# A change to a kernel

A Trainium2 kernel in Tile for eight cores. Each change is traced through the code before it is run; then its result is given, and at the end why.

## The reference

~~~python
import numpy as np
import jax
import jax.numpy as jnp
def _softmax(x, axis=-1):
    return jax.nn.softmax(x, axis=axis)
def _gelu(x):
    return jax.nn.gelu(x, approximate=True)
def _silu(x):
    return jax.nn.silu(x)
def _sigmoid(x):
    return jax.nn.sigmoid(x)
def _layernorm(x, axis=-1, eps=1e-05):
    m = jnp.mean(x, axis=axis, keepdims=True)
    v = jnp.var(x, axis=axis, keepdims=True)
    return (x - m) / jnp.sqrt(v + eps)
def _scatter_add(tgt, idx, src, axis=0):
    return tgt.at[idx].add(src)
def _segment_sum(src, seg, n):
    return jax.ops.segment_sum(src, seg, n)
kernel_name = 'mk_cond_resid_d1_seqx_r2_7e819d'
def setup_float32(seed: int=0):
    np.random.seed(seed)
    _w = jnp.asarray
    def _rec_inputs():
        import jax
        import jax.numpy as jnp
        _rk = jax.random.key(0)
        x = -0.000125 + 0.9999 * jax.random.normal(jax.random.fold_in(_rk, 1), (8, 512, 512), jnp.float32)
        _lenS = 512 - jax.random.randint(jax.random.fold_in(_rk, 7), (8,), 0, max(1, 512 // 4) + 1, jnp.int32)
        _lenS2 = 512 - jax.random.randint(jax.random.fold_in(_rk, 8), (8,), 0, max(1, 512 // 4) + 1, jnp.int32)
        cond_1024 = -0.00493535 + 1.00056 * jax.random.normal(jax.random.fold_in(_rk, 11), (8, 512), jnp.float32)
        return (x, cond_1024)
    x, cond_1024 = _rec_inputs()
    def _L0_cond_setup():
        import jax, jax.numpy as jnp
        import numpy as np
        import math
        N, T, D, H = (64, 256, 512, 512)
        def lstm_forward(x, h0, Wx, Wh, b):
            Hd = h0.shape[1]
            xW = jnp.einsum('ntd,dg->ntg', x, Wx) + b
            c0 = jnp.zeros_like(h0)
            def step(carry, xw_t):
                prev_h, prev_c = carry
                a = xw_t + prev_h @ Wh
                i = jax.nn.sigmoid(a[:, :Hd])
                f = jax.nn.sigmoid(a[:, Hd:2 * Hd])
                o = jax.nn.sigmoid(a[:, 2 * Hd:3 * Hd])
                g = jnp.tanh(a[:, 3 * Hd:])
                next_c = f * prev_c + i * g
                next_h = o * jnp.tanh(next_c)
                return ((next_h, next_c), next_h)
            (_, _), hs = jax.lax.scan(step, (h0, c0), jnp.swapaxes(xW, 0, 1))
            return jnp.swapaxes(hs, 0, 1)
        key = jax.random.key(0)
        k1, k2, k3, k4 = jax.random.split(key, 4)
        x = jax.random.normal(k1, (N, T, D), dtype=jnp.float32)
        h0 = jax.random.normal(k2, (N, H), dtype=jnp.float32)
        Wx = jax.random.normal(k3, (D, 4 * H), dtype=jnp.float32) / math.sqrt(D)
        Wh = jax.random.normal(k4, (H, 4 * H), dtype=jnp.float32) / math.sqrt(H)
        b = jnp.zeros((4 * H,), dtype=jnp.float32)
        return {'x': x, 'h0': h0, 'Wx': Wx, 'Wh': Wh, 'b': b}
    _L0_cond_all = _L0_cond_setup()
    _L0_cond_in = {k: v for k, v in _L0_cond_all.items() if k in ('Wx', 'Wh', 'b')}
    del _L0_cond_all
    return {'x': x, 'cond_1024': cond_1024, 'L0_cond_Wx': _L0_cond_in['Wx'], 'L0_cond_Wh': _L0_cond_in['Wh'], 'L0_cond_b': _L0_cond_in['b']}
def reference_float32(x, cond_1024, L0_cond_Wx, L0_cond_Wh, L0_cond_b):
    import jax
    import jax.numpy as jnp
    def _L0_cond_ref(x, h0, Wx, Wh, b):
        import jax, jax.numpy as jnp
        import numpy as np
        import math
        N, T, D, H = (64, 256, 512, 512)
        def lstm_forward(x, h0, Wx, Wh, b):
            Hd = h0.shape[1]
            xW = jnp.einsum('ntd,dg->ntg', x, Wx) + b
            c0 = jnp.zeros_like(h0)
            def step(carry, xw_t):
                prev_h, prev_c = carry
                a = xw_t + prev_h @ Wh
                i = jax.nn.sigmoid(a[:, :Hd])
                f = jax.nn.sigmoid(a[:, Hd:2 * Hd])
                o = jax.nn.sigmoid(a[:, 2 * Hd:3 * Hd])
                g = jnp.tanh(a[:, 3 * Hd:])
                next_c = f * prev_c + i * g
                next_h = o * jnp.tanh(next_c)
                return ((next_h, next_c), next_h)
            (_, _), hs = jax.lax.scan(step, (h0, c0), jnp.swapaxes(xW, 0, 1))
            return jnp.swapaxes(hs, 0, 1)
        return lstm_forward(x, h0, Wx, Wh, b)
    x = x + _L0_cond_ref(x, cond_1024, L0_cond_Wx, L0_cond_Wh, L0_cond_b)
    return x
_drawn_inputs = setup_float32
def setup_float32(seed=0):
    import zlib
    import numpy as np
    out = dict(_drawn_inputs(seed))
    spreads = {'L0_cond_b': (0.0, 0.1)}
    factors = {}
    for name, (base, spread) in spreads.items():
        noise = np.random.default_rng([zlib.crc32(name.encode()), seed]).standard_normal(out[name].shape)
        drawn = base * np.exp(spread * noise) if base else spread * noise
        out[name] = jnp.asarray(drawn.astype(out[name].dtype))
    for name, factor in factors.items():
        out[name] = (out[name] * factor).astype(out[name].dtype)
    return out
def setup_inputs():
    return {k: jnp.asarray(v).astype(jnp.bfloat16) for k, v in setup_float32(0).items()}
def reference(**inputs):
    out = reference_float32(**{k: v.astype(jnp.float32) for k, v in inputs.items()})
    return jax.tree.map(lambda v: v.astype(jnp.bfloat16), out)
~~~

## The kernel

This version passes the check below.

~~~python
import concourse.bass as bass
import concourse.tile as tile
from concourse import mybir
BF = mybir.dt.bfloat16
F32 = mybir.dt.float32
I32 = mybir.dt.int32
AF = mybir.ActivationFunctionType
OP = mybir.AluOpType
AX = mybir.AxisListType
ET = mybir.EngineType
N, T, D, H = 8, 512, 512, 512
W = 18
L = 11
S = 45
K = W + L
NJ = 47
GROUPS = ((0,), (1,), (2, 3))
THR = 2.0 ** -6
assert K - 1 + L * (S - 1) == T
def input_shard_spec():
    return {}
def sequential(tc, ins, out):
    nc = tc.nc
    x, cond, Wx, Wh, b = (ins[k] for k in ("x", "cond_1024", "L0_cond_Wx", "L0_cond_Wh", "L0_cond_b"))
    B = 8
    with (
        tc.sbuf_pool(name="sq", bufs=1) as const,
        tc.sbuf_pool(name="sqw", bufs=2) as work,
        tc.psum_pool(name="sqp", bufs=1) as psp,
    ):
        wx = const.tile([128, 4, 2048], BF, name="swx")
        wh = const.tile([128, 4, 2048], BF, name="swh")
        nc.sync.dma_start(out=wx[:], in_=Wx[:, :].rearrange("(k p) c -> p k c", p=128))
        nc.scalar.dma_start(out=wh[:], in_=Wh[:, :].rearrange("(k p) c -> p k c", p=128))
        brow = const.tile([16, 128], BF, name="sbrow")
        nc.sync.dma_start(out=brow[:], in_=b[:].rearrange("(t p) -> t p", p=128))
        crow = const.tile([N, 512], BF, name="scrow")
        nc.scalar.dma_start(out=crow[:], in_=cond[:, :])
        ident = const.tile([128, 128], BF, name="sid")
        nc.gpsimd.memset(ident[:], 0.0)
        nc.gpsimd.affine_select(out=ident[:], in_=ident[:], compare_op=OP.not_equal, fill=1.0,
                                base=0, pattern=[[-1, 128]], channel_multiplier=1)
        pt = psp.tile([128, 4, 64], BF, name="spt")
        nc.tensor.transpose(pt[:, 0, 0:16], brow[:], ident[0:16, 0:16])
        bT = const.tile([128, 16], F32, name="sbT")
        nc.vector.tensor_copy(bT[:], pt[:, 0, 0:16])
        h = const.tile([128, 4, N], BF, name="sh")
        c = const.tile([128, 4, N], F32, name="sc")
        pt = psp.tile([128, 4, 64], BF, name="spt")
        for k in range(4):
            nc.tensor.transpose(pt[:, k, 0:N], crow[:, k * 128 : k * 128 + 128], ident[0:N, 0:N])
        nc.vector.tensor_copy(h[:], pt[:, :, 0:N])
        nc.vector.memset(c[:], 0.0)
        with tc.For_i(0, T, B) as t0:
            xr = work.tile([N * B, D], BF, name="sxr")
            for n in range(N):
                (nc.scalar if n % 2 else nc.sync).dma_start(
                    out=xr[n * B : n * B + B, :], in_=x[n : n + 1, bass.ds(t0, B), :].rearrange("n t d -> (n t) d"))
            pt = psp.tile([128, 4, 64], BF, name="spt")
            for k in range(4):
                nc.tensor.transpose(pt[:, k, :], xr[:, k * 128 : k * 128 + 128], ident[0:64, 0:64])
            xT = work.tile([128, 4, 64], BF, name="sxT")
            nc.vector.tensor_copy(xT[:], pt[:])
            xw = work.tile([128, 16, N, B], F32, name="sxw")
            for r in range(2):
                ps = psp.tile([128, 8, 64], F32, name="spx")
                for u in range(8):
                    o = (r * 8 + u) * 128
                    for k in range(4):
                        nc.tensor.matmul(ps[:, u, :], wx[:, k, o : o + 128], xT[:, k, :], start=(k == 0), stop=(k == 3))
                nc.vector.tensor_tensor(xw[:, r * 8 : r * 8 + 8].rearrange("p u n t -> p u (n t)"), ps[:],
                                        bT[:, r * 8 : r * 8 + 8].unsqueeze(2).to_broadcast([128, 8, 64]), OP.add)
            ys = work.tile([128, 4, N, B], BF, name="sys")
            for t in range(B):
                ps = psp.tile([128, 16, N], F32, name="sps")
                for u in range(16):
                    for k in range(4):
                        nc.tensor.matmul(ps[:, u, :], wh[:, k, u * 128 : u * 128 + 128], h[:, k, :],
                                         start=(k == 0), stop=(k == 3))
                ga = work.tile([128, 16, N], F32, name="sga")
                nc.vector.tensor_tensor(ga[:], ps[:], xw[:, :, :, t], OP.add)
                gs = work.tile([128, 16, N], F32, name="sgs")
                nc.scalar.activation(gs[:, 0:12], ga[:, 0:12], AF.Sigmoid)
                nc.scalar.activation(gs[:, 12:16], ga[:, 12:16], AF.Tanh)
                nc.vector.tensor_tensor(c[:], gs[:, 4:8], c[:], OP.mult)
                ig = work.tile([128, 4, N], F32, name="sig")
                nc.vector.tensor_tensor(ig[:], gs[:, 0:4], gs[:, 12:16], OP.mult)
                nc.vector.tensor_tensor(c[:], c[:], ig[:], OP.add)
                th = work.tile([128, 4, N], F32, name="sth")
                nc.scalar.activation(th[:], c[:], AF.Tanh)
                nc.vector.tensor_tensor(h[:], gs[:, 8:12], th[:], OP.mult)
                nc.gpsimd.tensor_copy(ys[:, :, :, t], h[:])
            py = psp.tile([64, 4, 128], F32, name="spy")
            for k in range(4):
                nc.tensor.matmul(py[:, k, :], ys[:, k].rearrange("p n t -> p (n t)"), ident[:], start=True, stop=True)
            yo = work.tile([64, D], BF, name="syo")
            nc.vector.tensor_tensor(yo[:], py[:].rearrange("p k d -> p (k d)"), xr[:], OP.add)
            for n in range(N):
                (nc.scalar if n % 2 else nc.sync).dma_start(
                    out=out[n : n + 1, bass.ds(t0, B), :].rearrange("n t d -> (n t) d"), in_=yo[n * B : n * B + B, :])
def kernel(tc, ins, outs):
    nc = tc.nc
    x, cond, Wx, Wh, b = (ins[k] for k in ("x", "cond_1024", "L0_cond_Wx", "L0_cond_Wh", "L0_cond_b"))
    out = outs[0]
    pid = nc.partition_id()
    with (
        tc.sbuf_pool(name="const", bufs=1) as const,
        tc.sbuf_pool(name="work", bufs=2) as work,
        tc.psum_pool(name="pg", bufs=1) as pg,
        tc.psum_pool(name="pt", bufs=1) as ptp,
        tc.psum_pool(name="pp", bufs=2) as pp,
    ):
        wx = [const.tile([128, 4, 512], BF, name=f"wx{q}") for q in range(4)]
        wh = [const.tile([128, 2048], BF, name=f"wh{k}") for k in range(4)]
        xa = const.tile([NJ, 1, D], BF, name="xa")
        xb = const.tile([NJ, 10, D], BF, name="xb")
        xe = const.tile([W - 1, D], BF, name="xe")
        xT = [const.tile([128, 4, NJ], BF, name=f"xT{f}") for f in range(L)]
        xw = [const.tile([128, 16, NJ], BF, name=f"xw{f}") for f in range(L)]
        def xn(f):
            return xa[:, 0, :] if f == 10 else xb[:, f, :]
        def nrow(f):
            return 47 if f <= 5 else 46
        xs = x[bass.ds(pid, 1), :, :].rearrange("o t d -> (o t) d")
        xv = xs[0:506, :].rearrange("(j f) d -> j f d", f=L)
        for lo, hi in ((0, 32), (32, 46)):
            nc.sync.dma_start(out=xa[lo:hi], in_=xv[lo:hi, 10:11, :])
        brow = const.tile([16, 128], BF, name="brow")
        nc.scalar.dma_start(out=brow[:], in_=b[:].rearrange("(t p) -> t p", p=128))
        for q in range(4):
            (nc.scalar if q % 2 else nc.sync).dma_start(
                out=wx[q][:], in_=Wx[:, q * 512 : q * 512 + 512].rearrange("(k p) c -> p k c", p=128))
        for lo, hi in ((0, 32), (32, 46)):
            nc.sync.dma_start(out=xb[lo:hi], in_=xv[lo:hi, 0:10, :])
        nc.sync.dma_start(out=xb[46:47, 0:6, :], in_=xs[506:512, :].rearrange("(o f) d -> o f d", o=1))
        crow = const.tile([1, 512], BF, name="crow")
        nc.scalar.dma_start(out=crow[:], in_=cond[bass.ds(pid, 1), :])
        for k in range(4):
            (nc.scalar if k % 2 else nc.sync).dma_start(out=wh[k][:], in_=Wh[k * 128 : k * 128 + 128, :])
        nc.scalar.dma_start(out=xe[:], in_=xs[0 : W - 1, :])
        zid = const.tile([128, 384], BF, name="zid")
        nc.gpsimd.memset(zid[:], 0.0)
        nc.gpsimd.affine_select(out=zid[:, 128:256], in_=zid[:, 128:256], compare_op=OP.not_equal, fill=1.0,
                                base=0, pattern=[[-1, 128]], channel_multiplier=1)
        ident = zid[:, 128:256]
        nc.gpsimd.memset(xw[10][:, :, 0:1], 0.0)
        selO = {}
        for a in (1, 2):
            t = const.tile([NJ, 2 * S], BF, name=f"selO{a}")
            nc.gpsimd.memset(t[:], 0.0)
            nc.gpsimd.tensor_copy(t[:, S : 2 * S], zid[0:NJ, 128 + a : 128 + a + S])
            selO[a] = t
        ptb = ptp.tile([128, 4, 48], BF, name="ptr")
        nc.tensor.transpose(ptb[:, 0, 0:16], brow[:], ident[0:16, 0:16])
        bT = const.tile([128, 16], F32, name="bT")
        nc.vector.tensor_copy(bT[:], ptb[:, 0, 0:16])
        def pre_T(f):
            r = nrow(f)
            pt = ptp.tile([128, 4, 48], BF, name="ptr")
            for k in range(4):
                nc.tensor.transpose(pt[:, k, 0:r], xn(f)[0:r, k * 128 : k * 128 + 128], ident[0:r, 0:r])
            nc.vector.tensor_copy(xT[f][:, :, 0:r], pt[:, :, 0:r])
        def pre_mm(f, half):
            r = nrow(f)
            c0 = 1 if f == 10 else 0
            ps = pp.tile([128, 8, NJ], F32, name="pre")
            for u in range(8):
                q, m = divmod(half * 8 + u, 4)
                for k in range(4):
                    nc.tensor.matmul(ps[:, u, 0:r], wx[q][:, k, m * 128 : m * 128 + 128], xT[f][:, k, 0:r],
                                     start=(k == 0), stop=(k == 3))
            return ps, r, c0
        def pre_ev(f, half, st):
            ps, r, c0 = st
            nc.vector.tensor_tensor(xw[f][:, half * 8 : half * 8 + 8, c0 : c0 + r], ps[:, :, 0:r],
                                    bT[:, half * 8 : half * 8 + 8].unsqueeze(2).to_broadcast([128, 8, r]), OP.add)
        def precompute(f):
            pre_T(f)
            for half in range(2):
                pre_ev(f, half, pre_mm(f, half))
        snap_h = const.tile([128, 4, S], BF, name="snap_h")
        snap_c = const.tile([128, 4, S], F32, name="snap_c")
        widths = [2 * S + W - 1] + [2 * S] * 4 + [S]
        hist = [const.tile([128, 4, w], BF, name=f"hist{i}") for i, w in enumerate(widths)]
        ysb = [const.tile([w, 512], BF, name=f"y{i}") for i, w in enumerate(widths)]
        every = [const.tile([w, 8, 512], BF, name=f"every{i}") for i, w in enumerate(widths)]
        flg = const.tile([128, 1], F32, name="flg")
        flgs = const.tile([128, 8], F32, name="flgs")
        dif = const.tile([128, 2, 4, S - 1], F32, name="dif")
        with tc.collective(replica_groups=[list(range(8))], shared_outs=[flgs[:]] + [e[:] for e in every],
                           sems=7) as cc:
            order = [10] + list(range(10))
            for f in order[:4]:
                precompute(f)
            ptc = ptp.tile([128, 4, 48], BF, name="ptr")
            for k in range(4):
                nc.tensor.transpose(ptc[:, k, 0:1], crow[:, k * 128 : k * 128 + 128], ident[0:1, 0:1])
            hprev = cprev = None
            gates = [pg.tile([128, 4, len(ms), S], F32, name=f"ps{g}") for g, ms in enumerate(GROUPS)]
            for k in range(K):
                a, f = divmod(k - 1, L)
                if k == 0:
                    f, c0 = 10, 0
                else:
                    c0 = a + (1 if f == 10 else 0)
                if 1 <= k < 8:
                    precompute(order[k + 3])
                for g, ms in enumerate(GROUPS):
                    mv = xw[f][:].rearrange("p (q m) c -> p q m c", q=4)[:, :, ms[0] : ms[-1] + 1, c0 : c0 + S]
                    nc.tensor.matmul(gates[g][:], ident, mv, start=True, stop=(k == 0), skip_group_check=True)
                if k > 0:
                    lastk = GROUPS[-1]
                    blocks = [(m, kk) for kk in range(4) if kk not in lastk for m in range(4)]
                    blocks += [(m, kk) for m in range(4) for kk in lastk]
                    gof = {m: (g, i) for g, ms in enumerate(GROUPS) for i, m in enumerate(ms)}
                    for m, kk in blocks:
                        g, i = gof[m]
                        for q in range(4):
                            o = q * 512 + m * 128
                            nc.tensor.matmul(gates[g][:, q, i, :], wh[kk][:, o : o + 128], hprev[:, kk, :],
                                             start=False, stop=(kk == 3), skip_group_check=True)
                if k < W - 1:
                    ht = work.tile([128, 4, S], BF, name="h")
                elif k == W - 1:
                    ht = snap_h
                else:
                    i, par = divmod(k - W, 2)
                    ht = hist[i][:, :, par * S : par * S + S]
                ct = snap_c if k == W - 1 else work.tile([128, 4, S], F32, name="c")
                for g, ms in enumerate(GROUPS):
                    nm = len(ms)
                    sl = slice(ms[0], ms[-1] + 1)
                    gs = work.tile([128, 4, nm, S], BF, name=f"gs{g}")
                    nc.scalar.activation(gs[:, 0:2], gates[g][:, 0:2], AF.Sigmoid)
                    nc.scalar.activation(gs[:, 3], gates[g][:, 3], AF.Tanh)
                    nc.scalar.activation(gs[:, 2], gates[g][:, 2], AF.Sigmoid)
                    if k == 0:
                        nc.vector.tensor_tensor(ct[:, sl], gs[:, 0], gs[:, 3], OP.mult)
                    else:
                        fc = work.tile([128, nm, S], F32, name=f"fc{g}")
                        ig = work.tile([128, nm, S], BF, name=f"ig{g}")
                        nc.vector.tensor_tensor(fc[:], gs[:, 1], cprev[:, sl], OP.mult)
                        nc.vector.tensor_tensor(ig[:], gs[:, 0], gs[:, 3], OP.mult)
                        nc.vector.tensor_tensor(ct[:, sl], fc[:], ig[:], OP.add)
                    th = work.tile([128, nm, S], BF, name=f"th{g}")
                    nc.scalar.activation(th[:], ct[:, sl], AF.Tanh)
                    nc.vector.tensor_tensor(ht[:, sl], gs[:, 2], th[:], OP.mult)
                if k == 0:
                    nc.vector.tensor_copy(ht[:, :, 0:1], ptc[:, :, 0:1])
                elif k < W:
                    e0 = 2 * S + k - 1
                    nc.gpsimd.tensor_copy(hist[0][:, :, e0 : e0 + 1], ht[:, :, 0:1])
                hprev, cprev = ht, ct
                if k >= W and ((k - W) % 2 == 1 or k == K - 1):
                    i = (k - W) // 2
                    w = widths[i]
                    ks = [W + 2 * i] + ([W + 2 * i + 1] if w > S else [])
                    yp = pp.tile([w, 512], F32, name="pre")
                    first = True
                    if w > 2 * S:
                        nc.tensor.matmul(yp[:], zid[0 : W - 1, 128 - 2 * S : 128 + W - 1], xe[:], start=True,
                                         stop=False, skip_group_check=True)
                        first = False
                    for par, kk in enumerate(ks):
                        aa, ff = divmod(kk - 1, L)
                        if par == 0:
                            sel = zid[0 : S + aa, 128 + aa : 128 + aa + min(w, 2 * S)]
                        else:
                            sel = selO[aa][0 : S + aa, :]
                        nc.tensor.matmul(yp[0 : min(w, 2 * S)], sel, xn(ff)[0 : S + aa, :], start=first, stop=False,
                                         skip_group_check=True)
                        first = False
                    for kk in range(4):
                        nc.tensor.matmul(yp[:, kk * 128 : kk * 128 + 128], hist[i][:, kk, :], ident,
                                         start=False, stop=(kk == 3), skip_group_check=True)
                    nc.vector.tensor_copy(ysb[i][:], yp[:])
                    inc = cc.remote_dma_broadcast_einops(every[i][:], ysb[i][:], remote_sem=cc.sems[i],
                                                         repeat="R p f -> S p R f")
                    cc.wait_inc(cc.sems[i], inc, acquire=[every[i][:]])
                    for par, kk in enumerate(ks):
                        (nc.scalar if par else nc.sync).dma_start(
                            out=out[:, kk - 1 : kk - 1 + L * (S - 1) + 1 : L, :].rearrange("n j d -> j n d"),
                            in_=every[i][par * S : par * S + S])
                    if w > 2 * S:
                        nc.sync.dma_start(out=out[:, 0 : W - 1, :].rearrange("n j d -> j n d"),
                                          in_=every[i][2 * S : w])
            nc.vector.tensor_tensor(dif[:, 1], cprev[:, :, 0 : S - 1], snap_c[:, :, 1:S], OP.subtract)
            nc.vector.tensor_tensor(dif[:, 0], hprev[:, :, 0 : S - 1], snap_h[:, :, 1:S], OP.subtract)
            nc.vector.tensor_reduce(flg[:], dif[:].rearrange("p a b c -> p (a b c)"), AX.X, OP.max,
                                    apply_absolute_value=True)
            inc = cc.remote_dma_broadcast_einops(flgs[:], flg[:], remote_sem=cc.sems[6], repeat="R p f -> S p (R f)")
            cc.wait_inc(cc.sems[6], inc, acquire=[flgs[:]])
        ind = const.tile([128, 8], BF, name="ind")
        ones = const.tile([128, 1], BF, name="ones")
        nc.vector.memset(ones[:], 1.0)
        nc.vector.tensor_scalar(ind[:], flgs[:], THR, None, OP.is_gt)
        pf = ptp.tile([1, 8], F32, name="ptr")
        nc.tensor.matmul(pf[:], ones[:], ind[:], start=True, stop=True)
        cntf = const.tile([1, 1], F32, name="cntf")
        cnt = const.tile([1, 1], I32, name="cnt")
        nc.vector.tensor_reduce(cntf[:], pf[:], AX.X, OP.add)
        nc.vector.tensor_copy(cnt[:], cntf[:])
        flag = nc.values_load(cnt[:], min_val=0, max_val=1024, skip_runtime_bounds_check_because="a count of 1024 entries")
    with tc.If(flag > 0):
        sequential(tc, ins, out)
~~~

## The check

Each version is built for the chip and then run in the instruction-level simulator with its race detector on. The run must end, and the outputs must be finite and agree with the reference within bounds. A version can fail by a data race, a semaphore race, a deadlock, NaN or inf, wrong values, a read of memory that it has not written, or a refusal by the build. The simulator fills memory that was never written with NaN and refuses most reads of bytes that still belong to an earlier tile. Tile gives a tile its slot at its first write; tiles of one tag take their slots in the order in which the code first writes them, while other ready work may be reordered; a deadlock over slots is found when the kernel is built. The race detector takes semaphore waits and drains, with what follows from them, as order. Queue order serves between TensorE's matmuls and transposes, except in the row-tile case below; on another engine it does not order a compute instruction's write after an earlier compute instruction's read, whatever the distance. It also counts as data races, when nothing orders them, two engines on one PSUM bank and 32-partition quadrant, reads included; two matmuls from different row tiles of one tiling mode into one bank and quadrant; and two Pool instructions in which different Q7 cores both read or both write the same 16 partitions, the cores being counted from each operand's start partition. A wait on an engine's compute instruction covers its earlier compute instructions. Most reads of SBUF or PSUM bytes last written under another tensor's name are refused, padding included.

## Change 1, to the kernel above

~~~diff
--- before.py
+++ after.py
@@ -14,7 +14,6 @@
 S = 45
 K = W + L
 NJ = 47
-GROUPS = ((0,), (1,), (2, 3))
 THR = 2.0 ** -6
 assert K - 1 + L * (S - 1) == T
 def input_shard_spec():
@@ -100,206 +99,329 @@
                     out=out[n : n + 1, bass.ds(t0, B), :].rearrange("n t d -> (n t) d"), in_=yo[n * B : n * B + B, :])
 def kernel(tc, ins, outs):
     nc = tc.nc
-    x, cond, Wx, Wh, b = (ins[k] for k in ("x", "cond_1024", "L0_cond_Wx", "L0_cond_Wh", "L0_cond_b"))
     out = outs[0]
-    pid = nc.partition_id()
     with (
         tc.sbuf_pool(name="const", bufs=1) as const,
-        tc.sbuf_pool(name="work", bufs=2) as work,
+        tc.sbuf_pool(name="work", bufs=3) as work,
         tc.psum_pool(name="pg", bufs=1) as pg,
-        tc.psum_pool(name="pt", bufs=1) as ptp,
-        tc.psum_pool(name="pp", bufs=2) as pp,
+        tc.psum_pool(name="pp", bufs=4) as pp,
     ):
-        wx = [const.tile([128, 4, 512], BF, name=f"wx{q}") for q in range(4)]
-        wh = [const.tile([128, 2048], BF, name=f"wh{k}") for k in range(4)]
-        xa = const.tile([NJ, 1, D], BF, name="xa")
-        xb = const.tile([NJ, 10, D], BF, name="xb")
-        xe = const.tile([W - 1, D], BF, name="xe")
-        xT = [const.tile([128, 4, NJ], BF, name=f"xT{f}") for f in range(L)]
-        xw = [const.tile([128, 16, NJ], BF, name=f"xw{f}") for f in range(L)]
-        def xn(f):
-            return xa[:, 0, :] if f == 10 else xb[:, f, :]
-        def nrow(f):
-            return 47 if f <= 5 else 46
-        xs = x[bass.ds(pid, 1), :, :].rearrange("o t d -> (o t) d")
-        xv = xs[0:506, :].rearrange("(j f) d -> j f d", f=L)
-        for lo, hi in ((0, 32), (32, 46)):
-            nc.sync.dma_start(out=xa[lo:hi], in_=xv[lo:hi, 10:11, :])
-        brow = const.tile([16, 128], BF, name="brow")
-        nc.scalar.dma_start(out=brow[:], in_=b[:].rearrange("(t p) -> t p", p=128))
-        for q in range(4):
-            (nc.scalar if q % 2 else nc.sync).dma_start(
-                out=wx[q][:], in_=Wx[:, q * 512 : q * 512 + 512].rearrange("(k p) c -> p k c", p=128))
-        for lo, hi in ((0, 32), (32, 46)):
-            nc.sync.dma_start(out=xb[lo:hi], in_=xv[lo:hi, 0:10, :])
-        nc.sync.dma_start(out=xb[46:47, 0:6, :], in_=xs[506:512, :].rearrange("(o f) d -> o f d", o=1))
-        crow = const.tile([1, 512], BF, name="crow")
-        nc.scalar.dma_start(out=crow[:], in_=cond[bass.ds(pid, 1), :])
-        for k in range(4):
-            (nc.scalar if k % 2 else nc.sync).dma_start(out=wh[k][:], in_=Wh[k * 128 : k * 128 + 128, :])
-        nc.scalar.dma_start(out=xe[:], in_=xs[0 : W - 1, :])
-        zid = const.tile([128, 384], BF, name="zid")
-        nc.gpsimd.memset(zid[:], 0.0)
-        nc.gpsimd.affine_select(out=zid[:, 128:256], in_=zid[:, 128:256], compare_op=OP.not_equal, fill=1.0,
-                                base=0, pattern=[[-1, 128]], channel_multiplier=1)
-        ident = zid[:, 128:256]
-        nc.gpsimd.memset(xw[10][:, :, 0:1], 0.0)
-        selO = {}
-        for a in (1, 2):
-            t = const.tile([NJ, 2 * S], BF, name=f"selO{a}")
-            nc.gpsimd.memset(t[:], 0.0)
-            nc.gpsimd.tensor_copy(t[:, S : 2 * S], zid[0:NJ, 128 + a : 128 + a + S])
-            selO[a] = t
-        ptb = ptp.tile([128, 4, 48], BF, name="ptr")
-        nc.tensor.transpose(ptb[:, 0, 0:16], brow[:], ident[0:16, 0:16])
-        bT = const.tile([128, 16], F32, name="bT")
-        nc.vector.tensor_copy(bT[:], ptb[:, 0, 0:16])
-        def pre_T(f):
-            r = nrow(f)
-            pt = ptp.tile([128, 4, 48], BF, name="ptr")
-            for k in range(4):
-                nc.tensor.transpose(pt[:, k, 0:r], xn(f)[0:r, k * 128 : k * 128 + 128], ident[0:r, 0:r])
-            nc.vector.tensor_copy(xT[f][:, :, 0:r], pt[:, :, 0:r])
-        def pre_mm(f, half):
-            r = nrow(f)
-            c0 = 1 if f == 10 else 0
-            ps = pp.tile([128, 8, NJ], F32, name="pre")
-            for u in range(8):
-                q, m = divmod(half * 8 + u, 4)
-                for k in range(4):
-                    nc.tensor.matmul(ps[:, u, 0:r], wx[q][:, k, m * 128 : m * 128 + 128], xT[f][:, k, 0:r],
-                                     start=(k == 0), stop=(k == 3))
-            return ps, r, c0
-        def pre_ev(f, half, st):
-            ps, r, c0 = st
-            nc.vector.tensor_tensor(xw[f][:, half * 8 : half * 8 + 8, c0 : c0 + r], ps[:, :, 0:r],
-                                    bT[:, half * 8 : half * 8 + 8].unsqueeze(2).to_broadcast([128, 8, r]), OP.add)
-        def precompute(f):
-            pre_T(f)
-            for half in range(2):
-                pre_ev(f, half, pre_mm(f, half))
-        snap_h = const.tile([128, 4, S], BF, name="snap_h")
-        snap_c = const.tile([128, 4, S], F32, name="snap_c")
-        widths = [2 * S + W - 1] + [2 * S] * 4 + [S]
-        hist = [const.tile([128, 4, w], BF, name=f"hist{i}") for i, w in enumerate(widths)]
-        ysb = [const.tile([w, 512], BF, name=f"y{i}") for i, w in enumerate(widths)]
-        every = [const.tile([w, 8, 512], BF, name=f"every{i}") for i, w in enumerate(widths)]
-        flg = const.tile([128, 1], F32, name="flg")
-        flgs = const.tile([128, 8], F32, name="flgs")
-        dif = const.tile([128, 2, 4, S - 1], F32, name="dif")
-        with tc.collective(replica_groups=[list(range(8))], shared_outs=[flgs[:]] + [e[:] for e in every],
-                           sems=7) as cc:
-            order = [10] + list(range(10))
-            for f in order[:4]:
-                precompute(f)
-            ptc = ptp.tile([128, 4, 48], BF, name="ptr")
-            for k in range(4):
-                nc.tensor.transpose(ptc[:, k, 0:1], crow[:, k * 128 : k * 128 + 128], ident[0:1, 0:1])
-            hprev = cprev = None
-            gates = [pg.tile([128, 4, len(ms), S], F32, name=f"ps{g}") for g, ms in enumerate(GROUPS)]
-            for k in range(K):
-                a, f = divmod(k - 1, L)
-                if k == 0:
-                    f, c0 = 10, 0
-                else:
-                    c0 = a + (1 if f == 10 else 0)
-                if 1 <= k < 8:
-                    precompute(order[k + 3])
-                for g, ms in enumerate(GROUPS):
-                    mv = xw[f][:].rearrange("p (q m) c -> p q m c", q=4)[:, :, ms[0] : ms[-1] + 1, c0 : c0 + S]
-                    nc.tensor.matmul(gates[g][:], ident, mv, start=True, stop=(k == 0), skip_group_check=True)
-                if k > 0:
-                    lastk = GROUPS[-1]
-                    blocks = [(m, kk) for kk in range(4) if kk not in lastk for m in range(4)]
-                    blocks += [(m, kk) for m in range(4) for kk in lastk]
-                    gof = {m: (g, i) for g, ms in enumerate(GROUPS) for i, m in enumerate(ms)}
-                    for m, kk in blocks:
-                        g, i = gof[m]
-                        for q in range(4):
-                            o = q * 512 + m * 128
-                            nc.tensor.matmul(gates[g][:, q, i, :], wh[kk][:, o : o + 128], hprev[:, kk, :],
-                                             start=False, stop=(kk == 3), skip_group_check=True)
-                if k < W - 1:
-                    ht = work.tile([128, 4, S], BF, name="h")
-                elif k == W - 1:
-                    ht = snap_h
-                else:
-                    i, par = divmod(k - W, 2)
-                    ht = hist[i][:, :, par * S : par * S + S]
-                ct = snap_c if k == W - 1 else work.tile([128, 4, S], F32, name="c")
-                for g, ms in enumerate(GROUPS):
-                    nm = len(ms)
-                    sl = slice(ms[0], ms[-1] + 1)
-                    gs = work.tile([128, 4, nm, S], BF, name=f"gs{g}")
-                    nc.scalar.activation(gs[:, 0:2], gates[g][:, 0:2], AF.Sigmoid)
-                    nc.scalar.activation(gs[:, 3], gates[g][:, 3], AF.Tanh)
-                    nc.scalar.activation(gs[:, 2], gates[g][:, 2], AF.Sigmoid)
-                    if k == 0:
-                        nc.vector.tensor_tensor(ct[:, sl], gs[:, 0], gs[:, 3], OP.mult)
-                    else:
-                        fc = work.tile([128, nm, S], F32, name=f"fc{g}")
-                        ig = work.tile([128, nm, S], BF, name=f"ig{g}")
-                        nc.vector.tensor_tensor(fc[:], gs[:, 1], cprev[:, sl], OP.mult)
-                        nc.vector.tensor_tensor(ig[:], gs[:, 0], gs[:, 3], OP.mult)
-                        nc.vector.tensor_tensor(ct[:, sl], fc[:], ig[:], OP.add)
-                    th = work.tile([128, nm, S], BF, name=f"th{g}")
-                    nc.scalar.activation(th[:], ct[:, sl], AF.Tanh)
-                    nc.vector.tensor_tensor(ht[:, sl], gs[:, 2], th[:], OP.mult)
-                if k == 0:
-                    nc.vector.tensor_copy(ht[:, :, 0:1], ptc[:, :, 0:1])
-                elif k < W:
-                    e0 = 2 * S + k - 1
-                    nc.gpsimd.tensor_copy(hist[0][:, :, e0 : e0 + 1], ht[:, :, 0:1])
-                hprev, cprev = ht, ct
-                if k >= W and ((k - W) % 2 == 1 or k == K - 1):
-                    i = (k - W) // 2
-                    w = widths[i]
-                    ks = [W + 2 * i] + ([W + 2 * i + 1] if w > S else [])
-                    yp = pp.tile([w, 512], F32, name="pre")
-                    first = True
-                    if w > 2 * S:
-                        nc.tensor.matmul(yp[:], zid[0 : W - 1, 128 - 2 * S : 128 + W - 1], xe[:], start=True,
-                                         stop=False, skip_group_check=True)
-                        first = False
-                    for par, kk in enumerate(ks):
-                        aa, ff = divmod(kk - 1, L)
-                        if par == 0:
-                            sel = zid[0 : S + aa, 128 + aa : 128 + aa + min(w, 2 * S)]
-                        else:
-                            sel = selO[aa][0 : S + aa, :]
-                        nc.tensor.matmul(yp[0 : min(w, 2 * S)], sel, xn(ff)[0 : S + aa, :], start=first, stop=False,
-                                         skip_group_check=True)
-                        first = False
-                    for kk in range(4):
-                        nc.tensor.matmul(yp[:, kk * 128 : kk * 128 + 128], hist[i][:, kk, :], ident,
-                                         start=False, stop=(kk == 3), skip_group_check=True)
-                    nc.vector.tensor_copy(ysb[i][:], yp[:])
-                    inc = cc.remote_dma_broadcast_einops(every[i][:], ysb[i][:], remote_sem=cc.sems[i],
-                                                         repeat="R p f -> S p R f")
-                    cc.wait_inc(cc.sems[i], inc, acquire=[every[i][:]])
-                    for par, kk in enumerate(ks):
-                        (nc.scalar if par else nc.sync).dma_start(
-                            out=out[:, kk - 1 : kk - 1 + L * (S - 1) + 1 : L, :].rearrange("n j d -> j n d"),
-                            in_=every[i][par * S : par * S + S])
-                    if w > 2 * S:
-                        nc.sync.dma_start(out=out[:, 0 : W - 1, :].rearrange("n j d -> j n d"),
-                                          in_=every[i][2 * S : w])
-            nc.vector.tensor_tensor(dif[:, 1], cprev[:, :, 0 : S - 1], snap_c[:, :, 1:S], OP.subtract)
-            nc.vector.tensor_tensor(dif[:, 0], hprev[:, :, 0 : S - 1], snap_h[:, :, 1:S], OP.subtract)
-            nc.vector.tensor_reduce(flg[:], dif[:].rearrange("p a b c -> p (a b c)"), AX.X, OP.max,
-                                    apply_absolute_value=True)
-            inc = cc.remote_dma_broadcast_einops(flgs[:], flg[:], remote_sem=cc.sems[6], repeat="R p f -> S p (R f)")
-            cc.wait_inc(cc.sems[6], inc, acquire=[flgs[:]])
-        ind = const.tile([128, 8], BF, name="ind")
-        ones = const.tile([128, 1], BF, name="ones")
-        nc.vector.memset(ones[:], 1.0)
-        nc.vector.tensor_scalar(ind[:], flgs[:], THR, None, OP.is_gt)
-        pf = ptp.tile([1, 8], F32, name="ptr")
-        nc.tensor.matmul(pf[:], ones[:], ind[:], start=True, stop=True)
-        cntf = const.tile([1, 1], F32, name="cntf")
-        cnt = const.tile([1, 1], I32, name="cnt")
-        nc.vector.tensor_reduce(cntf[:], pf[:], AX.X, OP.add)
-        nc.vector.tensor_copy(cnt[:], cntf[:])
+        with tc.manual_schedule():
+            cnt = segments(tc, ins, out, const, work, pg, pp)
         flag = nc.values_load(cnt[:], min_val=0, max_val=1024, skip_runtime_bounds_check_because="a count of 1024 entries")
     with tc.If(flag > 0):
         sequential(tc, ins, out)
+def segments(tc, ins, out, const, work, pg, pp):
+    nc = tc.nc
+    x, cond, Wx, Wh, b = (ins[k] for k in ("x", "cond_1024", "L0_cond_Wx", "L0_cond_Wh", "L0_cond_b"))
+    wx = [const.tile([128, 4, 512], BF, name=f"wx{q}") for q in range(4)]
+    wh = [const.tile([128, 4, 512], BF, name=f"wh{k}") for k in range(4)]
+    xs = const.tile([NJ, L, D], BF, name="xs")
+    xe = const.tile([W - 1, D], BF, name="xe")
+    xT10 = const.tile([128, 4, NJ], BF, name="xT10")
+    xT1 = const.tile([128, 6, 4, NJ], BF, name="xT1")
+    xT2 = const.tile([128, 4, 4, NJ], BF, name="xT2")
+    xw10 = const.tile([128, 16, NJ], BF, name="xw10")
+    xw1 = const.tile([128, 16, 6, NJ], BF, name="xw1")
+    xw2 = [const.tile([128, 16, NJ], BF, name=f"xw2{f}") for f in range(4)]
+    wz = const.tile([128, 256], BF, name="wz")
+    zid = const.tile([128, 384], BF, name="zid")
+    brow = const.tile([16, 128], BF, name="brow")
+    crow = const.tile([1, 512], BF, name="crow")
+    bT = const.tile([128, 16], F32, name="bT")
+    tmp = const.tile([1, 1], F32, name="tmp")
+    def psum():
+        return pp.tile([128, 512], F32, name="pre")
+    def wxv(q):
+        return Wx[:, q * 512 : q * 512 + 512].rearrange("(k p) c -> p k c", p=128)
+    def whv(k):
+        return Wh[k * 128 : k * 128 + 128, :].rearrange("p (q c) -> p q c", q=4)
+    nc.vector.memset(wz[:], 0.0)
+    nc.vector.memset(tmp[:], 0.0)
+    nc.scalar.dma_start(out=wx[0][:, 2:4], in_=wxv(0)[:, 2:4])
+    nc.scalar.dma_start(out=brow[:], in_=b[:].rearrange("(t p) -> t p", p=128))
+    nc.scalar.activation(tmp[:], tmp[:], AF.Sigmoid)
+    nc.scalar.dma_start(out=wx[1][:], in_=wxv(1))
+    nc.scalar.dma_start(out=wx[3][:], in_=wxv(3))
+    nc.scalar.dma_start(out=wh[1][:], in_=whv(1))
+    nc.scalar.dma_start(out=wh[3][:], in_=whv(3))
+    nc.sync.dma_start(out=wx[0][:, 0:2], in_=wxv(0)[:, 0:2])
+    pid = nc.sync.partition_id()
+    xo = x[bass.ds(pid, 1), :, :].rearrange("o t d -> (o t) d")
+    xv = xo[0:506, :].rearrange("(j f) d -> j f d", f=L)
+    nc.sync.dma_start(out=xs[0:32], in_=xv[0:32])
+    nc.sync.dma_start(out=xs[32:46], in_=xv[32:46])
+    nc.sync.dma_start(out=xs[46:47, 0:6, :], in_=xo[506:512, :].rearrange("(o f) d -> o f d", o=1))
+    nc.sync.dma_start(out=wx[2][:], in_=wxv(2))
+    nc.sync.dma_start(out=crow[:], in_=cond[bass.ds(pid, 1), :])
+    nc.sync.dma_start(out=wh[0][:], in_=whv(0))
+    nc.sync.dma_start(out=wh[2][:], in_=whv(2))
+    nc.sync.dma_start(out=xe[:], in_=xo[0 : W - 1, :])
+    nc.gpsimd.memset(zid[:], 0.0)
+    nc.gpsimd.affine_select(out=zid[:, 128:256], in_=zid[:, 128:256], compare_op=OP.not_equal, fill=1.0,
+                            base=0, pattern=[[-1, 128]], channel_multiplier=1)
+    ident = zid[:, 128:256]
+    nc.gpsimd.memset(xw10[:, :, 0:1], 0.0)
+    selO = {}
+    for a in (1, 2):
+        t = const.tile([NJ, 2 * S], BF, name=f"selO{a}")
+        nc.gpsimd.memset(t[:], 0.0)
+        nc.gpsimd.tensor_copy(t[:, S : 2 * S], zid[0:NJ, 128 + a : 128 + a + S])
+        selO[a] = t
+    snap_h = const.tile([128, 4, S], BF, name="snap_h")
+    snap_c = const.tile([128, 4, S], F32, name="snap_c")
+    widths = [2 * S + W - 1] + [2 * S] * 4 + [S]
+    hist = [const.tile([128, 4, w], BF, name=f"hist{i}") for i, w in enumerate(widths)]
+    ysb = [const.tile([w, 512], BF, name=f"y{i}") for i, w in enumerate(widths)]
+    every = [const.tile([w, 8, 512], BF, name=f"every{i}") for i, w in enumerate(widths)]
+    flg = const.tile([128, 1], F32, name="flg")
+    flgs = const.tile([128, 8], F32, name="flgs")
+    dif = const.tile([128, 2, 4, S - 1], F32, name="dif")
+    ind = const.tile([128, 8], BF, name="ind")
+    ones = const.tile([128, 1], BF, name="ones")
+    cntf = const.tile([1, 1], F32, name="cntf")
+    cnt = const.tile([1, 1], I32, name="cnt")
+    nc.gpsimd.memset(ones[:], 1.0)
+    def nrow(f):
+        return 47 if f <= 5 else 46
+    def xTof(f):
+        return xT10[:] if f == 10 else (xT1[:, f] if f < 6 else xT2[:, f - 6])
+    def transposes(fs, eng):
+        ps = psum()[:, 0 : 8 * NJ].rearrange("p (f k c) -> p f k c", f=2, k=4)
+        for i, f in enumerate(fs):
+            r = nrow(f)
+            for k in range(4):
+                nc.tensor.matmul(ps[:, i, k, 0:r], xs[0:r, f, k * 128 : k * 128 + 128], ident[0:r, 0:r],
+                                 start=True, stop=True)
+        if len(fs) == 2:
+            r = nrow(fs[0])
+            dst = (xT1[:, fs[0] : fs[0] + 2] if fs[0] < 6 else xT2[:, fs[0] - 6 : fs[0] - 4])[:, :, :, 0:r]
+            src = ps[:, :, :, 0:r]
+        else:
+            r = nrow(fs[0])
+            dst, src = xTof(fs[0])[:, :, 0:r], ps[:, 0, :, 0:r]
+        eng(dst, src)
+    def vcopy(dst, src):
+        nc.vector.tensor_copy(dst, src)
+    def acopy(dst, src):
+        nc.scalar.copy(dst, src)
+    def unit(f, q):
+        r = nrow(f)
+        ps = psum()[:, 0 : 4 * NJ].rearrange("p (m c) -> p m c", m=4)
+        for m in range(4):
+            for k in range(4):
+                nc.tensor.matmul(ps[:, m, 0:r], wx[q][:, k, m * 128 : m * 128 + 128], xTof(f)[:, k, 0:r],
+                                 start=(k == 0), stop=(k == 3))
+        return f, q, ps
+    def unit_ev(f, q, ps):
+        r = nrow(f)
+        if f == 10:
+            dst = xw10[:, q * 4 : q * 4 + 4, 1 : 1 + r]
+        else:
+            dst = xw2[f - 6][:, q * 4 : q * 4 + 4, 0:r]
+        nc.vector.tensor_tensor(dst, ps[:, :, 0:r], bT[:, q * 4 : q * 4 + 4].unsqueeze(2).to_broadcast([128, 4, r]),
+                                OP.add)
+    def bulk(q, m):
+        u = q * 4 + m
+        ps = psum()[:, 0 : 6 * NJ].rearrange("p (f c) -> p f c", f=6)
+        for k in range(4):
+            nc.tensor.matmul(ps, wx[q][:, k, m * 128 : m * 128 + 128], xT1[:, :, k, :], start=(k == 0), stop=(k == 3))
+        if m % 2:
+            nc.scalar.activation(xw1[:, u], ps, AF.Identity, bias=bT[:, u : u + 1])
+        else:
+            nc.vector.tensor_scalar(xw1[:, u], ps, bT[:, u : u + 1], None, OP.add)
+    warm = psum()
+    for _ in range(14):
+        nc.tensor.matmul(warm[:, 0:256], wz[:, 0:128], wz[:], start=True, stop=True)
+    pb = psum()
+    nc.tensor.matmul(pb[:, 0:16], brow[:], ident[0:16, 0:16], start=True, stop=True)
+    nc.vector.tensor_copy(bT[:, 0:12], pb[:, 0:12])
+    nc.vector.tensor_scalar(bT[:, 12:16], pb[:, 12:16], 2.0, None, OP.mult)
+    transposes([10], vcopy)
+    transposes([0, 1], acopy)
+    transposes([2, 3], vcopy)
+    transposes([4, 5], acopy)
+    unit_ev(*unit(10, 0))
+    for m in range(4):
+        bulk(0, m)
+    unit_ev(*unit(10, 1))
+    for m in range(4):
+        bulk(1, m)
+    unit_ev(*unit(10, 2))
+    for m in range(2):
+        bulk(2, m)
+    for k in range(4):
+        nc.vector.tensor_scalar(wx[3][:, k], wx[3][:, k], 2.0, None, OP.mult)
+    unit_ev(*unit(10, 3))
+    gates = [pg.tile([128, 4, S], F32, name=f"ps{m}") for m in range(4)]
+    def xw_add(k):
+        a, f = divmod(k - 1, L)
+        if k == 0:
+            f, c0 = 10, 0
+        else:
+            c0 = a + (1 if f == 10 else 0)
+        src = xw10[:] if f == 10 else (xw1[:, :, f, :] if f < 6 else xw2[f - 6][:])
+        src = src.rearrange("p (q m) c -> p q m c", q=4)
+        for m in range(4):
+            nc.tensor.matmul(gates[m][:], ident, src[:, :, m, c0 : c0 + S], start=True, stop=(k == 0),
+                             skip_group_check=True)
+    BLOCKS = ((0, 0), (1, 0), (2, 0), (0, 1), (1, 1), (0, 2), (1, 2), (0, 3), (1, 3), (2, 1), (2, 2), (2, 3),
+              (3, 0), (3, 1), (3, 2), (3, 3))
+    def wh_blocks(hp):
+        for m, kk in BLOCKS:
+            for q in range(4):
+                nc.tensor.matmul(gates[m][:, q, :], wh[kk][:, q, m * 128 : m * 128 + 128], hp[:, kk, :],
+                                 start=False, stop=(kk == 3), skip_group_check=True)
+    state = {}
+    def cell(k, pool_work):
+        cp = state.get("c")
+        if k == W - 2:
+            ht, ct = snap_h, snap_c
+        else:
+            ct = work.tile([128, 4, S], F32, name="c")
+            if k < W:
+                ht = work.tile([128, 4, S], BF, name="h")
+            else:
+                i, par = divmod(k - W, 2)
+                ht = hist[i][:, :, par * S : par * S + S]
+        gs = [work.tile([128, 4, S], F32, name=f"gs{m}") for m in range(4)]
+        th = [work.tile([128, S], F32, name=f"th{m}") for m in range(4)]
+        ig = [work.tile([128, S], F32, name=f"ig{m}") for m in range(4)]
+        fc = [work.tile([128, S], F32, name=f"fc{m}") for m in range(4)]
+        for m in range(4):
+            nc.scalar.activation(gs[m][:], gates[m][:], AF.Sigmoid)
+        if cp is not None:
+            for m in range(4):
+                nc.gpsimd.tensor_tensor(fc[m][:], gs[m][:, 1], cp[:, m], OP.mult)
+        pool_work()
+        def v_ig(m):
+            nc.vector.scalar_tensor_tensor(ct[:, m] if cp is None else ig[m][:], gs[m][:, 3], -0.5, gs[m][:, 0],
+                                           OP.add, OP.mult)
+        def v_add(m):
+            if cp is not None:
+                nc.vector.tensor_tensor(ct[:, m], fc[m][:], ig[m][:], OP.add)
+        def v_h(m):
+            nc.vector.tensor_tensor(ht[:, m], gs[m][:, 2], th[m][:], OP.mult)
+        for fn, m in ((v_ig, 0), (v_ig, 1), (v_add, 0), (v_ig, 2), (v_add, 1), (v_add, 2), (v_ig, 3)):
+            fn(m)
+        nc.scalar.activation(th[0][:], ct[:, 0], AF.Tanh, scale=2.0)
+        v_h(0)
+        v_add(3)
+        nc.scalar.activation(th[1][:], ct[:, 1], AF.Tanh, scale=2.0)
+        v_h(1)
+        nc.scalar.activation(th[2][:], ct[:, 2], AF.Tanh, scale=2.0)
+        v_h(2)
+        nc.scalar.activation(th[3][:], ct[:, 3], AF.Tanh, scale=2.0)
+        v_h(3)
+        state["h"], state["c"] = ht, ct
+    def y_steps(i):
+        return [W + 2 * i] + ([W + 2 * i + 1] if widths[i] > S else [])
+    def y_x(i):
+        w = widths[i]
+        yp = psum()
+        first = True
+        if w > 2 * S:
+            nc.tensor.matmul(yp[0:w], zid[0 : W - 1, 128 - 2 * S : 128 + W - 1], xe[:], start=True,
+                             stop=False, skip_group_check=True)
+            first = False
+        for par, kk in enumerate(y_steps(i)):
+            aa, ff = divmod(kk - 1, L)
+            if par == 0:
+                sel = zid[0 : S + aa, 128 + aa : 128 + aa + min(w, 2 * S)]
+            else:
+                sel = selO[aa][0 : S + aa, :]
+            nc.tensor.matmul(yp[0 : min(w, 2 * S)], sel, xs[0 : S + aa, ff, :], start=first, stop=False,
+                             skip_group_check=True)
+            first = False
+        return yp
+    def y_h(i, yp):
+        for kk in range(4):
+            nc.tensor.matmul(yp[0 : widths[i], kk * 128 : kk * 128 + 128], hist[i][:, kk, :], ident,
+                             start=False, stop=(kk == 3), skip_group_check=True)
+    def y_store(i):
+        for par, kk in enumerate(y_steps(i)):
+            (nc.scalar if par and False else nc.sync).dma_start(
+                out=out[:, kk - 1 : kk - 1 + L * (S - 1) + 1 : L, :].rearrange("n j d -> j n d"),
+                in_=every[i][par * S : par * S + S])
+        if widths[i] > 2 * S:
+            nc.sync.dma_start(out=out[:, 0 : W - 1, :].rearrange("n j d -> j n d"),
+                              in_=every[i][2 * S : widths[i]])
+    with tc.collective(replica_groups=[list(range(8))], shared_outs=[flgs[:]] + [e[:] for e in every],
+                       sems=7) as cc:
+        def y_send(i):
+            return cc.remote_dma_broadcast_einops(every[i][:], ysb[i][:], remote_sem=cc.sems[i],
+                                                  repeat="R p f -> S p R f")
+        def y_recv(i, inc):
+            cc.wait_inc(cc.sems[i], inc, acquire=[every[i][:]])
+            y_store(i)
+        xw_add(0)
+        cell(0, lambda: None)
+        pc = psum()
+        for k in range(4):
+            nc.tensor.matmul(pc[:, k : k + 1], crow[:, k * 128 : k * 128 + 128], ident[0:1, 0:1], start=True, stop=True)
+        nc.vector.tensor_copy(state["h"][:, :, 0:1], pc[:, 0:4].unsqueeze(2))
+        nc.vector.memset(state["c"][:, :, 0:1], 0.0)
+        for m in range(2, 4):
+            bulk(2, m)
+        for m in range(4):
+            bulk(3, m)
+        transposes([6, 7], vcopy)
+        transposes([8, 9], acopy)
+        for k in range(4):
+            nc.vector.tensor_scalar(wh[k][:, 3], wh[k][:, 3], 2.0, None, OP.mult)
+        xw_add(1)
+        late = [(f, q) for f in range(6, 10) for q in range(4)]
+        pend = {}
+        incs = {}
+        for k in range(1, K):
+            wh_blocks(state["h"])
+            def pool_work():
+                if 2 <= k <= W:
+                    e0 = 2 * S + k - 2
+                    nc.gpsimd.tensor_copy(hist[0][:, :, e0 : e0 + 1], state["h"][:, :, 0:1])
+            hp, cpv = state.get("h"), state.get("c")
+            ev = []
+            if k < K - 1:
+                for _ in range(2):
+                    if late:
+                        ev.append(unit(*late.pop(0)))
+            j = k - W
+            if j >= 1 and j % 2 == 1:
+                pend[j // 2] = y_x(j // 2)
+            if j >= 2 and j % 2 == 0:
+                y_h(j // 2 - 1, pend[j // 2 - 1])
+            cell(k, pool_work)
+            if k + 1 < K:
+                xw_add(k + 1)
+            for e in ev:
+                unit_ev(*e)
+            if j >= 2 and j % 2 == 0:
+                i = j // 2 - 1
+                w = widths[i]
+                nc.scalar.copy(ysb[i][:], pend[i][0:w])
+                incs[i] = y_send(i)
+            if j >= 4 and j % 2 == 0:
+                y_recv(j // 2 - 2, incs[j // 2 - 2])
+            if k == K - 2:
+                state["f"] = (state["h"], state["c"])
+        fh, fcs = state["f"]
+        nc.gpsimd.tensor_tensor(dif[:, 1], fcs[:, :, 0 : S - 1], snap_c[:, :, 1:S], OP.subtract)
+        nc.gpsimd.tensor_tensor(dif[:, 0], fh[:, :, 0 : S - 1], snap_h[:, :, 1:S], OP.subtract)
+        i = len(widths) - 1
+        yp = y_x(i)
+        y_h(i, yp)
+        nc.scalar.copy(ysb[i][:, 0:256], yp[0:S, 0:256])
+        nc.vector.tensor_copy(ysb[i][:, 256:512], yp[0:S, 256:512])
+        incs[i] = y_send(i)
+        nc.vector.tensor_reduce(flg[:], dif[:].rearrange("p a b c -> p (a b c)"), AX.X, OP.max,
+                                apply_absolute_value=True)
+        incf = cc.remote_dma_broadcast_einops(flgs[:], flg[:], remote_sem=cc.sems[6], repeat="R p f -> S p (R f)")
+        y_recv(i - 1, incs[i - 1])
+        y_recv(i, incs[i])
+        cc.wait_inc(cc.sems[6], incf, acquire=[flgs[:]])
+    nc.vector.tensor_scalar(ind[:], flgs[:], THR, None, OP.is_gt)
+    pf = psum()
+    nc.tensor.matmul(pf[0:1, 0:8], ones[:], ind[:], start=True, stop=True)
+    nc.vector.tensor_reduce(cntf[:], pf[0:1, 0:8], AX.X, OP.add)
+    nc.vector.tensor_copy(cnt[:], cntf[:])
+    return cnt
~~~

### Trace

1. Hunks in order.
 - Hunk 1 deletes `GROUPS`.
 - Hunk 2, setup: the body moves into `segments`, run under `tc.manual_schedule()`. Pool `work` goes from 2 to 3 buffers. PSUM pools become `pg` (ps0..ps3) and `pp` with 4 buffers of tag `pre`. The core id is now `nc.sync.partition_id()`.
 - Layout: `xs` [47,11,512] replaces `xa`/`xb`; `wh[k]` is [128,4,512]; the projections are `xw10`, `xw1`, `xw2`.
 - Precompute: `transposes` by ordinary matmul, `unit`, `bulk`, and doubling of `wx[3]`, `wh[k][:,3]` and `bT[:,12:16]`.
 - Cell: one Sigmoid over four gates, `fc` on Pool, `scalar_tensor_tensor`, tanh with scale 2.
 - Loop: snapshot at W-2, final state at K-2, delayed y, sends and receives.
 - Tail: `ysb[5]` is copied by two engines; the flag count is formed in `segments`.

2. PSUM space. Each gate tile is 4·45·4 = 720 B, so one bank each, four banks. `psum()` is 512 fp32, one bank, four buffers. Total is 8 of 8. `sequential` opens its four one-buffer tags after these pools close. It fits.

3. SBUF space. `every` takes 6·8192 = 49152 B, `wx` and `wh` 32768, `xs` 11264, `xw*` 16544, `ysb` 6144, `hist` 4096. With the small tiles this is near 131 KB. `work` is 3·(720+360+2880+720+720+720) = 18360 B. About 150 KB lies far under 208 KiB.

4. Is any input read before it is written? `xs` rows 0..45 hold all 11 fields, row 46 only fields 0..5. `transposes` uses `nrow`: 47 for f≤5, 46 otherwise. The pairs (0,1), (2,3), (4,5) have 47 rows and (6,7), (8,9) have 46, so both members agree. `bulk` reads all 47 columns of `xT1`, all written. `xT2` column 46 is unwritten, but `unit` reads `0:r` with r=46.

5. Slice bounds in `xw_add`. k=0: f=10, c0=0, column 0 is zeroed by Pool. k=1: f=0, c0=0. k=11: f=10, c0=1, end 46. k=22: f=10, c0=2, end 47; `xw10` has 1+46 columns. k=17..21: f=5..9, c0=1, end 46. k=28: f=5, c0=2, end 47. All were written.

6. Are the late projections in time? `late` has 16 entries, two per trip, so f=6 is done in trip 2, f=7 in 4, f=8 in 6, f=9 in 8. `xw_add(7)` stands in trip 6, `xw_add(8)` in 7, `xw_add(9)` in 8, `xw_add(10)` in 9. Each follows its `unit_ev` in program order. In trip 8, f=9 is evacuated after `xw_add(9)`, which reads f=8. Closed.

7. Algebra. tanh(z) = 2·sigmoid(2z) - 1. `wx[3]` is doubled before `unit(10, 3)` and every `bulk(3, m)`; `wh[k][:, 3]` after cell 0 and before the first `wh_blocks`; the bias slice at once. `v_ig` gives (g' - 0.5)·i = i·g/2, so the state is c/2: c/2 = f·(c/2) + i·g/2, and `scale=2.0` restores c inside tanh. Doubling bf16 is exact. Gate order i, f, o, g matches `gs[:,0..3]`.

8. Start state. Column 0 of h comes from `pc`, with contraction over one partition of `crow`. Column 0 of c is memset to 0 after the tanh reads. `v_ig` writes `ct` directly in cell 0. `fc` and `ig` tiles of that cell are made but never written; slots come at first write, so they hold none.

9. Gate accumulation. `xw_add` starts each bank with one matmul over all 180 columns, and `wh_blocks` adds with `start=False`. By the Trainium skill's PSUM page the start clears only its bank, and each m has its own bank. `BLOCKS` has each (m,kk) once, kk ascending per m. `xw_add(k+1)` overwrites gates only after cell k's sigmoid, a dependency on the same tile. In `unit`, group m completes before m+1 starts.

10. Does manual order close a slot cycle? The first `pre` tiles are warm, pb, T10, T01; the fifth, T23, reuses warm's slot, whose last access is already issued. In trips 1..8 two unit tiles live until the trip's end, under four. From k=19 one y tile lives from odd j to the copy at even j. The `late` list is empty by then. `c` of k=27 is read after cell 28, which takes only one further tile of three. Every dependency points back in program order, so no cycle appears.

11. History. `pool_work` at k copies step k-1 to column 2S+k-2: k=2 gives column 90, k=18 gives column 106. That is 17 columns, width 107. At k=17 the source is `snap_h`; at k=18 `state["h"]` is still step 17, since it is replaced at the end of `cell`. The steps from 18 fill columns 0..89.

12. y pipeline. j=1 forms `pend[0]` and j=2 runs `y_h(0)` after steps 18 and 19; j=9 and j=10 serve i=4; the tail serves i=5 with step 28. Selector for kk=18 is aa=1, 46 rows, f=6; for kk=28 it is aa=2, 47 rows, f=5. For i=0, `zid[0:17, 38:145]` is 107 columns and starts the bank in every touched quadrant. All contractions begin at partition 0, so the row tile position is the same.

13. Sends and waits. Sends go at j=2,4,..,10 and in the tail; receives at j=4..10 for i=0..3, then 4 and 5. Each `cc.sems[i]` has one broadcast and one wait, and sem 6 serves `flgs`. Every core sends i before it waits on i, so no core cycle arises. `every[i]` and `ysb[i]` are used once each.

14. Snapshot. Step 27 column c against step 16 column c+1: the gap is 11 = L. `state["f"]` is taken at k=27. The c difference is halved, so the flag is looser there by two; outputs still begin at step 18, the warm-up of the passing code. A raised flag only runs `sequential`.

15. Tail suspicion: `nc.scalar.copy(ysb[i][:, 0:256], yp[0:S, 0:256])` and `nc.vector.tensor_copy(ysb[i][:, 256:512], ...)` read one bank in the same quadrants. The Trainium skill's PSUM page makes read against read a collision. Are they ordered? Tile serialises any same-bank pair of two engines within one tensor, and both read the same `yp`. The pair is ordered.

16. Operands. Pool touches only SBUF, among it `gs`, `cp`, `fc`, `dif` and `hist`. All its partitions begin at 0, so the Q7 cores line up. `scalar_tensor_tensor` reads two SBUF inputs from partition 0. `tensor_tensor` in `unit_ev` has one PSUM input. Matmul outputs are fp32, at most 512 columns. `pid` is a sync register and is used only by `nc.sync` DMAs. The manual schedule's treatment of waits is not printed; the verdict takes it to fix order only.

17. Weighing. No fault was found. The riskiest new access is the ACT and DVE pair on `yp`, closed by the serialisation of same-bank accesses within a tensor. Next comes slot reuse of `pre`, closed by at most two live tiles. The forecast is a pass.

Verdict before the run: it passes the check (chance of passing: 79 in 100).

### Result

The version passed the check.

## Why change 1 passed

A near version gave wrong values:

~~~text
AssertionError: relative error 2.025515e-01 > 2e-2
assert 0.20255153850908827 < 0.02
~~~

From that version to this one:

~~~diff
--- before.py
+++ after.py
@@ -391,7 +391,7 @@
             if j >= 2 and j % 2 == 0:
                 y_h(j // 2 - 1, pend[j // 2 - 1])
+            cell(k, pool_work)
             if k + 1 < K:
                 xw_add(k + 1)
-            cell(k, pool_work)
             for e in ev:
                 unit_ev(*e)
~~~

Each gate bank holds two things in turn: the sum for step k, and then the start of the sum for step k+1. `xw_add` writes all 180 columns of a bank with `start=True`, which by the Trainium skill's PSUM page overwrites the data it addresses. The sum must therefore be read first. In the passing version, `cell(k, pool_work)` stands before `xw_add(k + 1)`, so the Sigmoid on `gates[m]` reads the finished sum. Tile then makes the overwriting matmul wait for that read.

The near version has the two calls the other way round. Tile keeps the order in which the code writes the accesses, so nothing is unordered and no race is reported. In trips 1 to 27, however, the Sigmoid reads only the input projection of step k+1, and every `wh_blocks` term of step k has been erased. Only trip 28, which has no `xw_add` after it, reads a complete sum, and by then it is built on a wrong state. The values stay finite and give the printed relative error of 2.025515e-01 against 2e-2. The flag compares one segment's state with the next segment's, not with a reference; the error shows that the fallback did not mend the output. The rule comes from the code's order together with that PSUM page.

The trace in hindsight. The forecast was right. Step 9 decided it: it says that `xw_add(k+1)` overwrites the gates only after cell k's sigmoid, which is exactly what the near version breaks. Step 17 ranked the `yp` pair and the `pre` slots as the riskiest accesses instead, although the gate reuse is where the near version failed. The byte sums, slice ends, late projection trips and history columns recount as stated. Step 16 rested on an assumption about how `manual_schedule` treats waits, and step 15 relies on the same tracking. The pass settles both for the simulator only; the chip was not run.

To carry over. When a PSUM tile is reused across loop trips and the matmul that starts the next sum is placed early, check that every read of the finished sum stands before that `start=True` matmul in the code. Tile orders the accesses as written, so a swapped pair is no race; here, with `skip_group_check=True` on the gate matmuls, it gave wrong values.
